# A change to a kernel

A Trainium2 kernel in Tile for eight cores. Each change is traced through the code before it is run; then its result is given, and at the end why.

## The inputs

From the reference program:

~~~python
kernel_name = 'mk_decoder_preln_d1_seqx_r8_5a46d4'
~~~

The reference program's inputs, by name, type and shape, before any split over the cores:

~~~text
x: bfloat16 [32, 128, 128]
ctx_1024: bfloat16 [32, 128, 128]
L0_attn_W_attn: bfloat16 [384, 128]
L0_attn_b_attn: bfloat16 [384]
L0_attn_W_proj: bfloat16 [128, 128]
L0_attn_b_proj: bfloat16 [128]
L0_xattn_Wk: bfloat16 [128, 128]
L0_xattn_Wv: bfloat16 [128, 128]
L0_xattn_bv: bfloat16 [128]
L0_xattn_Wq: bfloat16 [128, 128]
L0_xattn_bq: bfloat16 [128]
L0_xattn_Wo: bfloat16 [128, 128]
L0_xattn_bo: bfloat16 [128]
L0_ffn_router_w: bfloat16 [8, 128]
L0_ffn_w_gate: bfloat16 [8, 128, 256]
L0_ffn_w_up: bfloat16 [8, 128, 256]
L0_ffn_w_down: bfloat16 [8, 256, 128]
L0_ffn_sw_gate: bfloat16 [128, 256]
L0_ffn_sw_up: bfloat16 [128, 256]
L0_ffn_sw_down: bfloat16 [256, 128]
L0_ffn_gate_w: bfloat16 [1, 128]
~~~

## The kernel

This version passes the check below. Lines that stand in the diff are not repeated here, as marked.

~~~python
import numpy as np
import ml_dtypes
from contextlib import ExitStack
import concourse.bass as bass
import concourse.tile as tile
# ... lines 6 to 19 stand in the diff
def _consts():
    d2 = np.arange(0, HD // 2, dtype=np.float32)
    theta = (1.0 / 10000.0 ** (2.0 * d2 / HD)).astype(np.float32)
# ... lines 23 to 49 stand in the diff
        W = es.enter_context(tc.tile_pool(name="work", bufs=2))
        PT = es.enter_context(tc.tile_pool(name="ptile", bufs=3))
        PB = es.enter_context(tc.psum_pool(name="ps_big", bufs=2))
        PM = es.enter_context(tc.psum_pool(name="ps_m", bufs=3))
        PA = es.enter_context(tc.psum_pool(name="ps_acc", bufs=1))
        def load(eng, shape, dt, src, name):
# ... lines 56 to 69 stand in the diff
        wqx = P.tile([128, C + 1], BF, name="wqx")
        nc.sync.dma_start(out=wqx[:, 0:C], in_=ins["L0_xattn_Wq"][:])
        nc.sync.dma_start(out=wqx[:, C:C + 1], in_=ins["L0_xattn_bq"][:].unsqueeze(1))
        wkx = load(nc.sync, [128, C], BF, ins["L0_xattn_Wk"][:], "wkx")
        wvx = load(nc.sync, [128, C], BF, ins["L0_xattn_Wv"][:], "wvx")
        wox = load(nc.sync, [128, C], BF, ins["L0_xattn_Wo"][:], "wox")
        bvx = load(nc.sync, [128, 1], BF, ins["L0_xattn_bv"][:].unsqueeze(1), "bvx")
        borow = load(nc.sync, [1, C], BF, ins["L0_xattn_bo"][:].unsqueeze(0), "borow")
# ... lines 78 to 84 stand in the diff
        nc.sync.dma_start(out=wg[:, 0:8, :], in_=ins["L0_ffn_w_gate"][:].rearrange("e d f -> d e f"))
        nc.sync.dma_start(out=wg[:, 8, :], in_=ins["L0_ffn_sw_gate"][:])
        nc.sync.dma_start(out=wu[:, 0:8, :], in_=ins["L0_ffn_w_up"][:].rearrange("e d f -> d e f"))
# ... lines 88 to 315 stand in the diff
~~~

## The check

Each version is built for the chip and then run in the instruction-level simulator with its race detector on. The run must end, and the outputs must be finite and agree with the reference within bounds. A version can fail by a data race, a semaphore race, a deadlock, NaN or inf, wrong values, a read of memory that it has not written, or a refusal by the build. The simulator fills memory that was never written with NaN and refuses most reads of bytes that still belong to an earlier tile. Tile gives a tile its slot at its first write; tiles of one tag take their slots in the order in which the code first writes them, while other ready work may be reordered; a deadlock over slots is found when the kernel is built.

## Change 1, to the kernel above

~~~diff
--- before.py
+++ after.py
@@ -6,14 +6,19 @@
 from concourse import mybir
 from concourse.kernels.custom_comms.mesh import tile_mesh_allgather_device
 F32 = mybir.dt.float32
+I32 = mybir.dt.int32
 BF = mybir.dt.bfloat16
 FH = mybir.dt.float16
 ALU = mybir.AluOpType
 ACT = mybir.ActivationFunctionType
 AX = mybir.AxisListType
+ENG = mybir.EngineType
 B, T, C, NH, HD, E, F = 4, 128, 128, 16, 8, 8, 256
 G, GB = 2, 2
 GT = GB * T
+SC1 = float(1.0 / np.sqrt(HD))
+SC2 = float(1.0 / np.sqrt(C))
+RD_LO, RD_HI = 1e-30, 1e28
 def input_shard_spec():
     s = (("core_a", "core_b", "hbm"), None, None)
     return {"x": s, "ctx_1024": s}
@@ -23,27 +28,24 @@
     ang = np.einsum("n,d->nd", np.arange(1, T + 1, dtype=np.float32), theta)
     ang = np.concatenate([ang, ang], axis=-1)
     f = (np.cos(ang) + np.sin(ang)).astype(np.float32)
-    frep = np.tile(f.T, (NH, 1))
-    hm = np.zeros((128, 4), np.float32)
+    frep = np.tile(f.T, (NH, 1)).astype(np.float32)
+    perm = np.arange(T).reshape(T // 2, 2).T.reshape(-1)
+    fq = np.zeros((128, 4, T), np.float32)
     for c in range(128):
-        hm[c, (c % 32) // 8] = 1.0
-    eps = np.full((128, 1), 1e-5, np.float32)
-    cf = np.concatenate([frep, hm, eps], axis=1).astype(np.float32)
-    ident = np.eye(128, dtype=np.float32)
-    tri = (np.arange(128)[:, None] <= np.arange(128)[None, :]).astype(np.float32)
-    cb = np.concatenate([ident, tri], axis=1).astype(ml_dtypes.bfloat16)
-    sel = np.zeros((9, 9, 128), np.float32)
-    for e in range(9):
-        sel[e, e, :] = 1.0
-    return cf, cb, ident.astype(np.float16), sel.reshape(9, -1).astype(np.float16)
+        fq[c, (c % 32) // 8] = frep[c, perm]
+    cf = np.concatenate([frep, fq.reshape(128, -1)], axis=1).astype(np.float32)
+    tri = (np.arange(T)[:, None] <= perm[None, :]).astype(np.float32)
+    pm = (np.arange(T)[:, None] == perm[None, :]).astype(np.float32)
+    cb = np.concatenate([pm, tri], axis=1).astype(ml_dtypes.bfloat16)
+    sh = np.roll(np.eye(128, dtype=np.float32), 64, axis=1).astype(np.float16)
+    return cf, cb, sh
 def kernel(tc: tile.TileContext, ins: dict, outs: list) -> None:
     nc = tc.nc
     out = outs[0]
-    cf_np, cb_np, ih_np, sel_np = _consts()
+    cf_np, cb_np, sh_np = _consts()
     cf_d = nc.inline_tensor(cf_np, name="const_f32")
     cb_d = nc.inline_tensor(cb_np, name="const_bf16")
-    ih_d = nc.inline_tensor(ih_np, name="const_idh")
-    sel_d = nc.inline_tensor(sel_np, name="const_sel")
+    sh_d = nc.inline_tensor(sh_np, name="const_shift")
     V, S, PE, GP = nc.vector, nc.scalar, nc.tensor, nc.gpsimd
     with ExitStack() as es:
         P = es.enter_context(tc.tile_pool(name="persist", bufs=1))
@@ -56,14 +58,29 @@
             t = P.tile(shape, dt, name=name)
             eng.dma_start(out=t[:], in_=src)
             return t
+        ones = P.tile([128, 128], BF, name="ones")
+        GP.memset(ones[:], 1.0)
+        ih = P.tile([128, 128], FH, name="ih")
+        ib = P.tile([128, 128], BF, name="ib")
+        for dst in (ib, ih):
+            GP.affine_select(out=dst[:], in_=ones[:], pattern=[[-1, 128]], compare_op=ALU.is_equal, fill=0.0,
+                             base=0, channel_multiplier=1)
+        eps = P.tile([128, 1], F32, name="eps")
+        V.memset(eps[:], 1e-5)
+        vaug = P.tile([128, B, NH, HD + 1], FH, name="vaug")
+        V.memset(vaug[:], 1.0)
+        v2 = P.tile([128, B, C + 1], BF, name="v2")
+        V.memset(v2[:], 1.0)
+        onesb = ones
+        xv = ins["x"][:].rearrange("b t d -> t b d")
+        x_sb = P.tile([128, B, C], BF, name="x_sb")
+        nc.sync.dma_start(out=x_sb[:, 0:2, :], in_=xv[:, 0:2, :])
+        wat = load(nc.scalar, [128, 3, C], BF, ins["L0_attn_W_attn"][:].rearrange("(g c) d -> c g d", g=3), "wat")
         S.preload_act_table_set("natural_log_exp_and_others")
-        xv = ins["x"][:].rearrange("b t d -> t b d")
-        x_sb = [load(nc.sync, [128, GB, C], BF, xv[:, g * GB:(g + 1) * GB, :], f"x{g}") for g in range(G)]
-        ih = load(nc.scalar, [128, C], FH, ih_d[:, :], "ih")
-        wat = load(nc.scalar, [128, 3, C], BF, ins["L0_attn_W_attn"][:].rearrange("(g c) d -> c g d", g=3), "wat")
-        cb = load(nc.sync, [128, 2 * C], BF, cb_d[:, :], "cb")
+        nc.sync.dma_start(out=x_sb[:, 2:4, :], in_=xv[:, 2:4, :])
+        cf = load(nc.scalar, [128, 5 * T], F32, cf_d[:, :], "cf")
         batt = load(nc.sync, [128, 3], BF, ins["L0_attn_b_attn"][:].rearrange("(g c) -> c g", g=3), "batt")
-        cf = load(nc.sync, [128, cf_np.shape[1]], F32, cf_d[:, :], "cf")
+        cb = load(nc.scalar, [128, 2 * C], BF, cb_d[:, :], "cb")
         wpr = load(nc.sync, [128, C], BF, ins["L0_attn_W_proj"][:], "wpr")
         bprow = load(nc.sync, [1, C], BF, ins["L0_attn_b_proj"][:].unsqueeze(0), "bprow")
         ctx_sb = load(nc.sync, [128, B, C], BF, ins["ctx_1024"][:].rearrange("b t d -> t b d"), "ctx_sb")
@@ -78,7 +95,6 @@
         rw = P.tile([9, C], BF, name="rw")
         nc.sync.dma_start(out=rw[0:8, :], in_=ins["L0_ffn_router_w"][:])
         nc.sync.dma_start(out=rw[8:9, :], in_=ins["L0_ffn_gate_w"][:])
-        sel = load(nc.sync, [9, 9 * 128], FH, sel_d[:, :], "sel")
         wg = P.tile([128, 9, F], BF, name="wg")
         wu = P.tile([128, 9, F], BF, name="wu")
         wd = P.tile([128, 9, 2, C], BF, name="wd")
@@ -88,228 +104,288 @@
         nc.sync.dma_start(out=wu[:, 8, :], in_=ins["L0_ffn_sw_up"][:])
         nc.sync.dma_start(out=wd[:, 0:8, :, :], in_=ins["L0_ffn_w_down"][:].rearrange("e (k p) d -> p e k d", p=128))
         nc.sync.dma_start(out=wd[:, 8, :, :], in_=ins["L0_ffn_sw_down"][:].rearrange("(k p) d -> p k d", p=128))
-        ib, tri = cb[:, 0:128], cb[:, 128:256]
-        frep, hm, eps = cf[:, 0:128], cf[:, 128:132], cf[:, 132:133]
-        onesb = P.tile([1, 512], BF, name="onesb")
-        GP.memset(onesb[:], 1.0)
-        vaug = P.tile([128, B, NH, HD + 1], FH, name="vaug")
-        GP.memset(vaug[:], 1.0)
-        v2 = P.tile([128, B, C + 1], BF, name="v2")
-        GP.memset(v2[:], 1.0)
-        def layernorm_T(srcs, g, tag, evac):
-            st = W.tile([128, GB, 6], F32, name="st", tag="st" + tag)
-            mv = W.tile([128, GB, 2], F32, name="mv", tag="mv" + tag)
-            rs = W.tile([128, GB], F32, name="rs", tag="rs" + tag)
-            for b in range(GB):
-                V.bn_stats(out=st[:, b, :], in_=srcs[b])
-                V.bn_aggr(out=mv[:, b, :], in_=st[:, b, :])
-            S.activation(out=rs[:], in_=mv[:, :, 1], func=ACT.Ln, bias=eps)
-            S.activation(out=rs[:], in_=rs[:], func=ACT.Exp, scale=-0.5)
-            xn = W.tile([128, GB, C], FH, name="xn", tag="xn" + tag)
-            tp = PM.tile([128, GB, T], FH, name="tp", tag="m")
-            for b in range(GB):
-                V.tensor_scalar(out=xn[:, b, :], in0=srcs[b], scalar1=mv[:, b, 0:1], scalar2=rs[:, b:b + 1],
-                                op0=ALU.subtract, op1=ALU.mult)
-                PE.transpose(tp[:, b, :], xn[:, b, :], ih[:])
-            xT = P.tile([128, GB, T], FH, name="xT" + tag + str(g))
-            evac(out=xT[:], in_=tp[:])
-            return xT
-        wT_ps = PM.tile([128, 4, C], BF, name="wT_ps", tag="m")
+        shf = load(nc.sync, [128, C], FH, sh_d[:, :], "shf")
+        frep, fq = cf[:, 0:T], cf[:, T:5 * T].rearrange("c (h t) -> c h t", h=4)
+        pmat, tri = cb[:, 0:128], cb[:, 128:256]
+        def norm(src, tag, dst):
+            st = W.tile([128, 6], F32, name="st", tag="st")
+            mv = W.tile([128, 2], F32, name="mv", tag="mv")
+            rs = W.tile([128, 1], F32, name="rs", tag="rs")
+            V.bn_stats(out=st[:], in_=src)
+            V.bn_aggr(out=mv[:], in_=st[:])
+            S.activation(out=rs[:], in_=mv[:, 1:2], func=ACT.Ln, bias=eps[:])
+            r = S.activation(out=rs[:], in_=rs[:], func=ACT.Exp, scale=-0.5)
+            V.tensor_scalar(out=dst, in0=src, scalar1=mv[:, 0:1], scalar2=rs[:], op0=ALU.subtract, op1=ALU.mult)
+            return r
+        def transp(dst, src, ev):
+            tp = PM.tile([128, T], FH, name="tp", tag="m")
+            PE.transpose(tp[:], src, ih[:])
+            ev(out=dst, in_=tp[:])
+        wT_ps = PM.tile([128, 3, C], BF, name="wT_ps", tag="m")
         wT = P.tile([128, 4, C], BF, name="wT")
         for i in range(3):
-            PE.transpose(wT_ps[:, i, :], wat[:, i, :], ib)
-        PE.transpose(wT_ps[:, 3, :], wpr[:], ib)
-        S.copy(out=wT[:], in_=wT_ps[:])
+            PE.transpose(wT_ps[:, i, :], wat[:, i, :], ib[:])
+        S.copy(out=wT[:, 0:3, :], in_=wT_ps[:])
         qm, kT = [], []
-        for g in range(G):
-            xT = layernorm_T([x_sb[g][:, b, :] for b in range(GB)], g, "a", V.tensor_copy)
-            ps = PM.tile([128, 2, GB, T], F32, name="qk_ps", tag="m")
-            for i in range(2):
-                PE.matmul(ps[:, i], lhsT=wT[:, i, :], rhs=xT[:], start=True, stop=True)
-            vps = PM.tile([128, GB, C], F32, name="vps", tag="m")
-            for b in range(GB):
-                PE.matmul(vps[:, b, :], lhsT=xT[:, b, :], rhs=wT[:, 2, :], start=True, stop=True)
-            qT = W.tile([128, GB, T], FH, name="qT", tag="qT")
-            kt = P.tile([128, GB, T], FH, name=f"kT{g}")
-            for i, dst in ((0, qT), (1, kt)):
-                V.scalar_tensor_tensor(out=dst[:], in0=ps[:, i], scalar=batt[:, i:i + 1],
-                                       in1=frep.unsqueeze(1).to_broadcast([128, GB, T]), op0=ALU.add, op1=ALU.mult)
-            q4 = P.tile([128, 4, GB, T], FH, name=f"qm{g}")
-            for h in range(4):
-                if h % 2 == 0:
-                    V.tensor_scalar(out=q4[:, h], in0=qT[:], scalar1=hm[:, h:h + 1], scalar2=None, op0=ALU.mult)
-                else:
-                    GP.tensor_scalar(out=q4[:, h], in0=qT[:], scalar1=hm[:, h:h + 1], scalar2=None, op0=ALU.mult)
-            S.copy(out=vaug[:, g * GB:(g + 1) * GB, :, 0:HD], in_=vps[:].rearrange("k b (h d) -> k b h d", h=NH))
+        def qkv(b):
+            xn = W.tile([128, C], FH, name="xn1", tag="xn1")
+            norm(x_sb[:, b, :], "a", xn[:])
+            xT = W.tile([128, T], FH, name="xT1", tag="xT1")
+            transp(xT[:], xn[:], V.tensor_copy)
+            ps = PM.tile([128, 3, T], F32, name="qkv_ps", tag="m")
+            PE.matmul(ps[:, 1], lhsT=wT[:, 1, :], rhs=xT[:], start=True, stop=True)
+            PE.matmul(ps[:, 0], lhsT=wT[:, 0, :], rhs=xT[:].rearrange("c (p j) -> c j p", j=2), start=True, stop=True)
+            PE.matmul(ps[:, 2], lhsT=xT[:], rhs=wT[:, 2, :], start=True, stop=True)
+            kt = P.tile([128, T], FH, name=f"kT{b}")
+            q4 = P.tile([128, 4, T], FH, name=f"qm{b}")
+            V.scalar_tensor_tensor(out=kt[:], in0=ps[:, 1], scalar=batt[:, 1:2], in1=frep, op0=ALU.add, op1=ALU.mult)
+            V.scalar_tensor_tensor(out=q4[:], in0=ps[:, 0].unsqueeze(1).to_broadcast([128, 4, T]), scalar=batt[:, 0:1], in1=fq,
+                                   op0=ALU.add, op1=ALU.mult)
+            S.copy(out=vaug[:, b, :, 0:HD], in_=ps[:, 2].rearrange("k (h d) -> k h d", h=NH))
             qm.append(q4)
             kT.append(kt)
-        ypss = []
-        for g in range(G):
-            yps = PA.tile([128, GB, NH, 16], F32, name="yps", tag="y")
-            ypss.append(yps)
+        def attn(b, yv):
+            for half in range(2):
+                sps = PB.tile([128, 2, 512], F32, name="sps", tag="big")
+                for jj in range(2):
+                    j = half * 2 + jj
+                    PE.matmul(sps[:, jj, :], lhsT=kT[b][32 * j:32 * j + 32, :], rhs=qm[b][32 * j:32 * j + 32, :, :], start=True, stop=True)
+                pt = PT.tile([128, 8, T], BF, name="pt", tag="pt")
+                S.activation(out=pt[:], in_=sps[:], func=ACT.Exp, scale=SC1)
+                pm = PT.tile([128, 8, T], BF, name="pm", tag="pm")
+                if half == 0:
+                    GP.affine_select(out=pm[:].rearrange("k h (j p) -> k h j p", j=2), in_=pt[:].rearrange("k h (j p) -> k h j p", j=2),
+                                     pattern=[[0, 8], [1, 2], [2, T // 2]], compare_op=ALU.is_ge, fill=0.0, base=0, channel_multiplier=-1)
+                else:
+                    V.tensor_tensor(out=pm[:], in0=pt[:], in1=tri.unsqueeze(1).to_broadcast([128, 8, T]), op=ALU.mult)
+                for hh in range(8):
+                    h = half * 8 + hh
+                    PE.matmul(yv[:, h, 0:HD + 1], lhsT=pm[:, hh, :], rhs=vaug[:, b, h, :], start=True, stop=True)
+        def attn_exact(b, yv):
+            tps = PM.tile([128, T], BF, name="tps", tag="m")
+            PE.transpose(tps[:], tri, ib[:])
+            neg = W.tile([128, T], F32, name="neg", tag="neg")
+            V.tensor_scalar(out=neg[:], in0=tps[:], scalar1=-1.0, scalar2=1e30, op0=ALU.add, op1=ALU.mult)
+            for half in range(2):
+                sps = PB.tile([128, 2, 4, T], F32, name="spx", tag="big")
+                for jj in range(2):
+                    j = half * 2 + jj
+                    for h in range(4):
+                        PE.matmul(sps[:, jj, h, :], lhsT=qm[b][32 * j:32 * j + 32, h, :], rhs=kT[b][32 * j:32 * j + 32, :], start=True, stop=True)
+                sm = W.tile([128, 8, T], F32, name="sm", tag="sm", bufs=1)
+                V.tensor_tensor(out=sm[:], in0=sps[:].rearrange("q j h k -> q (j h) k"), in1=neg[:].unsqueeze(1).to_broadcast([128, 8, T]), op=ALU.add)
+                mxx = W.tile([128, 8], F32, name="mxx", tag="mxx")
+                V.tensor_reduce(out=mxx[:], in_=sm[:], axis=AX.X, op=ALU.max)
+                V.tensor_tensor(out=sm[:], in0=sm[:], in1=mxx[:].unsqueeze(2).to_broadcast([128, 8, T]), op=ALU.subtract)
+                pt = PT.tile([128, 8, T], BF, name="ptx", tag="pt")
+                S.activation(out=pt[:], in_=sm[:], func=ACT.Exp, scale=SC1)
+                tpx = PM.tile([128, 8, T], BF, name="tpx", tag="m")
+                for hh in range(8):
+                    PE.transpose(tpx[:, hh, :], pt[:, hh, :], ib[:])
+                pm = PT.tile([128, 8, T], BF, name="pmx", tag="pm")
+                V.tensor_copy(out=pm[:], in_=tpx[:])
+                for hh in range(8):
+                    h = half * 8 + hh
+                    PE.matmul(yv[:, h, 0:HD + 1], lhsT=pm[:, hh, :], rhs=vaug[:, b, h, :], start=True, stop=True)
+        cc = {}
+        def proj_prep():
+            wps = PM.tile([128, 2, C], BF, name="wps", tag="m")
+            PE.transpose(wps[:, 0, :], wpr[:], ib[:])
+            V.tensor_copy(out=wT[:, 3, :], in_=wps[:, 0, :])
+            bps = PM.tile([1, 512], F32, name="bps", tag="m")
+            PE.matmul(bps[:, 0:C], lhsT=batt[:, 2:3], rhs=wT[:, 3, :], start=True, stop=False)
+            PE.matmul(bps[:, 0:C], lhsT=onesb[0:1, 0:1], rhs=bprow[:], start=False, stop=True)
+            bp4 = P.tile([1, C], BF, name="bp4")
+            V.tensor_copy(out=bp4[:], in_=bps[:, 0:C])
+            cc["bp4"] = bp4
+        def ctx_prep():
+            ctp = PM.tile([128, B + 1, T], BF, name="ctp", tag="m")
+            for b in range(B):
+                PE.transpose(ctp[:, b, :], ctx_sb[:, b, :], ib[:])
+            PE.transpose(ctp[:, B, :], wox[:], ib[:])
+            ctxT = P.tile([128, B + 1, T], BF, name="ctxT")
+            V.tensor_copy(out=ctxT[:], in_=ctp[:])
+            woT = ctxT[:, B, :]
+            mps = PM.tile([128, 512], F32, name="mps", tag="m")
+            PE.matmul(mps[:, 0:C + 1], lhsT=wkx[:], rhs=wqx[:], start=True, stop=True)
+            PE.matmul(mps[:, C + 1:2 * C + 1], lhsT=wvx[:], rhs=woT, start=True, stop=True)
+            mb = P.tile([128, 2 * C + 1], BF, name="mb")
+            V.tensor_copy(out=mb[:], in_=mps[:, 0:2 * C + 1])
+            b2s = PM.tile([1, 512], F32, name="b2s", tag="m")
+            PE.matmul(b2s[:, 0:C], lhsT=bvx[:], rhs=woT, start=True, stop=False)
+            PE.matmul(b2s[:, 0:C], lhsT=onesb[0:1, 0:1], rhs=borow[:], start=False, stop=True)
+            bo4 = P.tile([1, B, C], BF, name="bo4")
+            V.tensor_copy(out=bo4[:], in_=b2s[:, 0:C].unsqueeze(1).to_broadcast([1, B, C]))
+            kps = PM.tile([128, B, T], F32, name="kps", tag="m")
+            PE.matmul(kps[:], lhsT=mb[:, 0:C], rhs=ctxT[:, 0:B, :], start=True, stop=True)
+            kpT = P.tile([128, B, T], FH, name="kpT")
+            V.tensor_copy(out=kpT[:], in_=kps[:])
+            v2ps = PM.tile([128, B, C], F32, name="v2ps", tag="m")
+            for b in range(B):
+                PE.matmul(v2ps[:, b, :], lhsT=ctxT[:, b, :], rhs=mb[:, C + 1:2 * C + 1], start=(b == 0), stop=False, skip_group_check=True)
+            PE.matmul(v2ps[:], lhsT=onesb[0:1, 0:T], rhs=bo4[:], start=False, stop=True, skip_group_check=True)
+            V.tensor_copy(out=v2[:, :, 0:C], in_=v2ps[:])
+            bkps = PM.tile([128, 512], F32, name="bkps", tag="m")
+            for b in range(B):
+                PE.matmul(bkps[:, b:b + 1], lhsT=ctxT[:, b, :], rhs=mb[:, C:C + 1], start=True, stop=True)
+            bk = P.tile([128, B], F32, name="bk")
+            V.tensor_scalar(out=bk[:], in0=bkps[:, 0:B], scalar1=SC2, scalar2=None, op0=ALU.mult)
+            rwp = PM.tile([128, 16], BF, name="rwp", tag="m")
+            PE.transpose(rwp[:, 0:9], rw[:], ib[0:9, 0:9])
+            rwT = P.tile([128, 9], BF, name="rwT")
+            V.tensor_copy(out=rwT[:], in_=rwp[:, 0:9])
+            cc.update(ctxT=ctxT, mb=mb, kpT=kpT, bk=bk, rwT=rwT)
+        x2 = [P.tile([128, C], F32, name=f"x2_{b}") for b in range(B)]
+        x2h = [P.tile([128, C], FH, name=f"x2h_{b}") for b in range(B)]
+        xn3 = [P.tile([128, C], FH, name=f"xn3_{b}") for b in range(B)]
+        n3T = [P.tile([128, GB, T], FH, name=f"n3T_{g}") for g in range(G)]
+        D = [P.tile([128, 9, T], FH, name=f"D_{b}") for b in range(B)]
+        rds = [P.tile([128, GB, NH + 1], F32, name=f"rds_{g}") for g in range(G)]
+        last_exp = [None]
+        def chain(b, yv, exact=False):
+            g, gb = b // GB, b % GB
+            y = W.tile([128, NH, HD], FH, name="y", tag="y")
+            rd = W.tile([128, NH], F32, name="rd", tag="rd") if exact else rds[g][:, gb, 0:NH]
+            V.reciprocal(out=rd[:], in_=yv[:, :, HD])
+            V.tensor_tensor(out=y[:], in0=yv[:, :, 0:HD], in1=rd[:].unsqueeze(2).to_broadcast([128, NH, HD]), op=ALU.mult)
+            x1p = PM.tile([128, C], F32, name="x1p", tag="m")
+            PE.matmul(x1p[:], lhsT=pmat, rhs=x_sb[:, b, :], start=True, stop=False)
+            PE.matmul(x1p[:], lhsT=onesb[0:1, 0:T], rhs=cc["bp4"][:], start=False, stop=False)
+            yT = W.tile([128, T], FH, name="yT", tag="yT")
+            transp(yT[:], y[:].rearrange("q h d -> q (h d)"), V.tensor_copy)
+            PE.matmul(x1p[:], lhsT=yT[:], rhs=wT[:, 3, :], start=False, stop=True)
+            x1 = W.tile([128, C], F32, name="x1", tag="x1")
+            xn2 = W.tile([128, C], FH, name="xn2", tag="xn2")
+            norm(x1p[:], "b", xn2[:])
+            S.copy(out=x1[:], in_=x1p[:])
+            n2T = W.tile([128, T], FH, name="n2T", tag="n2T")
+            transp(n2T[:], xn2[:], V.tensor_copy)
+            s2 = PM.tile([128, T], F32, name="s2", tag="m")
+            p2 = W.tile([128, T], BF, name="p2", tag="p2")
+            if not exact:
+                PE.matmul(s2[:], lhsT=cc["kpT"][:, b, :], rhs=n2T[:], start=True, stop=True)
+                S.activation(out=p2[:], in_=s2[:], func=ACT.Exp, bias=cc["bk"][:, b:b + 1], scale=SC2)
+            else:
+                PE.matmul(s2[:], lhsT=n2T[:], rhs=cc["kpT"][:, b, :], start=True, stop=False)
+                PE.matmul(s2[:], lhsT=cc["mb"][:, C:C + 1].to_broadcast([128, T]), rhs=cc["ctxT"][:, b, :], start=False, stop=True)
+                m2 = W.tile([128, 1], F32, name="m2", tag="m2")
+                V.tensor_reduce(out=m2[:], in_=s2[:], axis=AX.X, op=ALU.max)
+                V.tensor_scalar(out=m2[:], in0=m2[:], scalar1=-SC2, scalar2=None, op0=ALU.mult)
+                pq = W.tile([128, T], BF, name="pq", tag="pq")
+                S.activation(out=pq[:], in_=s2[:], func=ACT.Exp, bias=m2[:], scale=SC2)
+                pqT = PM.tile([128, T], BF, name="pqT", tag="m")
+                PE.transpose(pqT[:], pq[:], ib[:])
+                V.tensor_copy(out=p2[:], in_=pqT[:])
+            o2 = PM.tile([128, C + 1], F32, name="o2", tag="m")
+            PE.matmul(o2[:], lhsT=p2[:], rhs=v2[:, b, :], start=True, stop=True)
+            rd2 = W.tile([128, 1], F32, name="rd2", tag="rd2") if exact else rds[g][:, gb, NH:NH + 1]
+            V.reciprocal(out=rd2[:], in_=o2[:, C:C + 1])
+            V.scalar_tensor_tensor(out=x2[b][:], in0=o2[:, 0:C], scalar=rd2[:], in1=x1[:], op0=ALU.mult, op1=ALU.add)
+            norm(x2[b][:], "c", xn3[b][:])
+            GP.tensor_copy(out=x2h[b][:], in_=x2[b][:])
+            transp(n3T[g][:, gb, :], xn3[b][:], V.tensor_copy)
+            lg = PM.tile([128, 16], F32, name="lg", tag="m")
+            PE.matmul(lg[:, 0:9], lhsT=n3T[g][:, gb, :], rhs=cc["rwT"][:], start=True, stop=True)
+            mx = W.tile([128, 8], F32, name="mx", tag="mx")
+            V.max(out=mx[:], in_=lg[:, 0:8])
+            z = W.tile([128, 9], F32, name="z", tag="z")
+            V.tensor_scalar(out=z[:, 0:8], in0=lg[:, 0:8], scalar1=mx[:, 0:1], scalar2=None, op0=ALU.subtract)
+            V.tensor_scalar(out=z[:, 8:9], in0=lg[:, 8:9], scalar1=-1.0, scalar2=None, op0=ALU.mult)
+            ez = W.tile([128, 9], F32, name="ez", tag="ez")
+            r = S.activation(out=ez[:], in_=z[:], func=ACT.Exp)
+            keep = W.tile([128, 8], F32, name="keep", tag="keep")
+            V.scalar_tensor_tensor(out=keep[:], in0=lg[:, 0:8], scalar=mx[:, 1:2], in1=ez[:, 0:8], op0=ALU.is_ge, op1=ALU.mult)
+            dn = W.tile([128, 2], F32, name="dn", tag="dn")
+            V.tensor_reduce(out=dn[:, 0:1], in_=ez[:, 0:8], axis=AX.X, op=ALU.add)
+            V.tensor_scalar(out=dn[:, 1:2], in0=ez[:, 8:9], scalar1=1.0, scalar2=None, op0=ALU.add)
+            rdn = W.tile([128, 2], F32, name="rdn", tag="rdn")
+            V.reciprocal(out=rdn[:], in_=dn[:])
+            cw = W.tile([128, 9], FH, name="cw", tag="cw")
+            V.tensor_scalar(out=cw[:, 0:8], in0=keep[:], scalar1=rdn[:, 0:1], scalar2=None, op0=ALU.mult)
+            V.tensor_copy(out=cw[:, 8:9], in_=rdn[:, 1:2])
+            for lo, hi in ((0, 2), (2, 9)):
+                GP.affine_select(out=D[b][:, lo:hi, :], in_=cw[:, lo:hi].unsqueeze(2).to_broadcast([128, hi - lo, T]), pattern=[[0, hi - lo], [-1, T]],
+                                 compare_op=ALU.is_equal, fill=0.0, base=0, channel_multiplier=1)
+            last_exp[0] = r
+        def ffn(g, acc, first_silu=None):
             for b in range(GB):
-                for half in range(2):
-                    sps = PB.tile([128, 2, 512], F32, name="sps", tag="big")
-                    for jj in range(2):
-                        j = half * 2 + jj
-                        PE.matmul(sps[:, jj, :], lhsT=kT[g][32 * j:32 * j + 32, b, :],
-                                  rhs=qm[g][32 * j:32 * j + 32, :, b, :], start=True, stop=True)
-                    pt = PT.tile([128, 8, T], BF, name="pt", tag="pt")
-                    S.activation(out=pt[:], in_=sps[:], func=ACT.Exp, scale=float(1.0 / np.sqrt(HD)))
-                    pm = PT.tile([128, 8, T], BF, name="pm", tag="pm")
-                    if half == 0:
-                        GP.affine_select(out=pm[:], in_=pt[:], pattern=[[0, 8], [1, T]], compare_op=ALU.is_ge,
-                                         fill=0.0, base=0, channel_multiplier=-1)
-                    else:
-                        V.tensor_tensor(out=pm[:], in0=pt[:], in1=tri.unsqueeze(1).to_broadcast([128, 8, T]), op=ALU.mult)
-                    for hh in range(8):
-                        h = half * 8 + hh
-                        PE.matmul(yps[:, b, h, 0:HD + 1], lhsT=pm[:, hh, :], rhs=vaug[:, g * GB + b, h, :], start=True, stop=True)
-            if g == 0:
-                bps = PM.tile([1, 512], F32, name="bps", tag="m")
-                PE.matmul(bps[:, 0:C], lhsT=batt[:, 2:3], rhs=wT[:, 3, :], start=True, stop=False)
-                PE.matmul(bps[:, 0:C], lhsT=onesb[:, 0:1], rhs=bprow[:], start=False, stop=True)
-                bp4 = P.tile([1, GB, C], BF, name="bp4")
-                V.tensor_copy(out=bp4[:], in_=bps[:, 0:C].unsqueeze(1).to_broadcast([1, GB, C]))
-                ctp = PM.tile([128, B + 1, T], BF, name="ctp", tag="m")
-                for b in range(B):
-                    PE.transpose(ctp[:, b, :], ctx_sb[:, b, :], ib)
-                PE.transpose(ctp[:, B, :], wox[:], ib)
-                ctxT = P.tile([128, B + 1, T], BF, name="ctxT")
-                V.tensor_copy(out=ctxT[:], in_=ctp[:])
-                woT = ctxT[:, B, :]
-                mps = PM.tile([128, 512], F32, name="mps", tag="m")
-                PE.matmul(mps[:, 0:C + 1], lhsT=wkx[:], rhs=wqx[:], start=True, stop=True)
-                PE.matmul(mps[:, C + 1:2 * C + 1], lhsT=wvx[:], rhs=woT, start=True, stop=True)
-                mb = P.tile([128, 2 * C + 1], BF, name="mb")
-                V.tensor_copy(out=mb[:], in_=mps[:, 0:2 * C + 1])
-                b2s = PM.tile([1, 512], F32, name="b2s", tag="m")
-                PE.matmul(b2s[:, 0:C], lhsT=bvx[:], rhs=woT, start=True, stop=False)
-                PE.matmul(b2s[:, 0:C], lhsT=onesb[:, 0:1], rhs=borow[:], start=False, stop=True)
-                bo4 = P.tile([1, B, C], BF, name="bo4")
-                V.tensor_copy(out=bo4[:], in_=b2s[:, 0:C].unsqueeze(1).to_broadcast([1, B, C]))
-                kps = PM.tile([128, B, T], F32, name="kps", tag="m")
-                PE.matmul(kps[:], lhsT=mb[:, 0:C], rhs=ctxT[:, 0:B, :], start=True, stop=True)
-                kpT = P.tile([128, B, T], FH, name="kpT")
-                V.tensor_copy(out=kpT[:], in_=kps[:])
-                v2ps = PM.tile([128, B, C], F32, name="v2ps", tag="m")
-                for b in range(B):
-                    PE.matmul(v2ps[:, b, :], lhsT=ctxT[:, b, :], rhs=mb[:, C + 1:2 * C + 1], start=(b == 0), stop=False, skip_group_check=True)
-                PE.matmul(v2ps[:], lhsT=onesb[:, 0:T], rhs=bo4[:], start=False, stop=True, skip_group_check=True)
-                V.tensor_copy(out=v2[:, :, 0:C], in_=v2ps[:])
-                bkps = PM.tile([128, 512], F32, name="bkps", tag="m")
-                for b in range(B):
-                    PE.matmul(bkps[:, b:b + 1], lhsT=ctxT[:, b, :], rhs=mb[:, C:C + 1], start=True, stop=True)
-                bk = P.tile([128, B], F32, name="bk")
-                V.tensor_scalar(out=bk[:], in0=bkps[:, 0:B], scalar1=float(1.0 / np.sqrt(C)), scalar2=None, op0=ALU.mult)
-                rwp = PM.tile([128, 16], BF, name="rwp", tag="m")
-                PE.transpose(rwp[:, 0:9], rw[:], ib[0:9, 0:9])
-                rwT = P.tile([128, 9], BF, name="rwT")
-                V.tensor_copy(out=rwT[:], in_=rwp[:, 0:9])
-        x2s, x3T, cwTs = [], [], []
-        for g in range(G):
-            yps = ypss[g]
-            rden = W.tile([128, GB, NH], F32, name="rden", tag="rden")
-            V.reciprocal(out=rden[:], in_=yps[:, :, :, HD])
-            y = W.tile([128, GB * NH, HD], FH, name="y", tag="y")
-            V.tensor_tensor(out=y[:], in0=yps[:].rearrange("q b h e -> q (b h) e")[:, :, 0:HD],
-                            in1=rden[:].rearrange("q b h -> q (b h)").unsqueeze(2).to_broadcast([128, GB * NH, HD]), op=ALU.mult)
-            x1p = PM.tile([128, GB, C], F32, name="x1p", tag="m")
-            for b in range(GB):
-                PE.matmul(x1p[:, b, :], lhsT=ib, rhs=x_sb[g][:, b, :], start=(b == 0), stop=False, skip_group_check=True)
-                PE.matmul(x1p[:, b, :], lhsT=onesb[:, 0:T], rhs=bp4[:, b, :], start=False, stop=False, skip_group_check=True)
-            ytp = PM.tile([128, GB, T], FH, name="ytp", tag="m")
-            y2 = y[:].rearrange("q (b h) d -> q b (h d)", b=GB)
-            for b in range(GB):
-                PE.transpose(ytp[:, b, :], y2[:, b, :], ih[:])
-            yT = W.tile([128, GB, T], FH, name="yT", tag="yT")
-            V.tensor_copy(out=yT[:], in_=ytp[:])
-            for b in range(GB):
-                PE.matmul(x1p[:, b, :], lhsT=yT[:, b, :], rhs=wT[:, 3, :], start=False, stop=True, skip_group_check=True)
-            x1 = W.tile([128, GB, C], F32, name="x1", tag="x1")
-            S.copy(out=x1[:], in_=x1p[:])
-            n2T = layernorm_T([x1p[:, b, :] for b in range(GB)], g, "b", V.tensor_copy)
-            s2 = PM.tile([128, GB, T], F32, name="s2", tag="m")
-            p2 = W.tile([128, GB, T], BF, name="p2", tag="p2")
-            o2 = PM.tile([128, GB, 256], F32, name="o2", tag="m")
-            for b in range(GB):
-                bb = g * GB + b
-                PE.matmul(s2[:, b, :], lhsT=kpT[:, bb, :], rhs=n2T[:, b, :], start=True, stop=True)
-            for b in range(GB):
-                bb = g * GB + b
-                S.activation(out=p2[:, b, :], in_=s2[:, b, :], func=ACT.Exp, bias=bk[:, bb:bb + 1], scale=float(1.0 / np.sqrt(C)))
-                PE.matmul(o2[:, b, 0:C + 1], lhsT=p2[:, b, :], rhs=v2[:, bb, :], start=True, stop=True)
-            rd2 = W.tile([128, GB], F32, name="rd2", tag="rd2")
-            V.reciprocal(out=rd2[:], in_=o2[:, :, C])
-            x2 = P.tile([128, GB, C], F32, name=f"x2{g}")
-            for b in range(GB):
-                V.scalar_tensor_tensor(out=x2[:, b, :], in0=o2[:, b, 0:C], scalar=rd2[:, b:b + 1], in1=x1[:, b, :], op0=ALU.mult, op1=ALU.add)
-            n3T = layernorm_T([x2[:, b, :] for b in range(GB)], g, "c", V.tensor_copy)
-            lgp = PM.tile([128, GB, 16], F32, name="lgp", tag="m")
-            for b in range(GB):
-                PE.matmul(lgp[:, b, 0:9], lhsT=n3T[:, b, :], rhs=rwT[:], start=True, stop=True)
-            lg = W.tile([128, GB, 9], F32, name="lg", tag="lg")
-            V.tensor_copy(out=lg[:], in_=lgp[:, :, 0:9])
-            mx = W.tile([128, GB, 8], F32, name="mx", tag="mx")
-            for b in range(GB):
-                V.max(out=mx[:, b, :], in_=lg[:, b, 0:8])
-            z = W.tile([128, GB, 9], F32, name="z", tag="z")
-            V.tensor_tensor(out=z[:, :, 0:8], in0=lg[:, :, 0:8], in1=mx[:, :, 0:1].to_broadcast([128, GB, 8]), op=ALU.subtract)
-            V.tensor_scalar(out=z[:, :, 8:9], in0=lg[:, :, 8:9], scalar1=-1.0, scalar2=None, op0=ALU.mult)
-            ez = W.tile([128, GB, 9], F32, name="ez", tag="ez")
-            S.activation(out=ez[:], in_=z[:], func=ACT.Exp)
-            keep = W.tile([128, GB, 8], F32, name="keep", tag="keep")
-            V.tensor_tensor(out=keep[:], in0=lg[:, :, 0:8], in1=mx[:, :, 1:2].to_broadcast([128, GB, 8]), op=ALU.is_ge)
-            dn = W.tile([128, GB, 2], F32, name="dn", tag="dn")
-            V.tensor_reduce(out=dn[:, :, 0], in_=ez[:, :, 0:8], axis=AX.X, op=ALU.add)
-            V.tensor_scalar(out=dn[:, :, 1:2], in0=ez[:, :, 8:9], scalar1=1.0, scalar2=None, op0=ALU.add)
-            rdn = W.tile([128, GB, 2], F32, name="rdn", tag="rdn")
-            V.reciprocal(out=rdn[:], in_=dn[:])
-            V.tensor_tensor(out=keep[:], in0=keep[:], in1=ez[:, :, 0:8], op=ALU.mult)
-            cw = W.tile([128, GB, 9], FH, name="cw", tag="cw")
-            V.tensor_tensor(out=cw[:, :, 0:8], in0=keep[:], in1=rdn[:, :, 0:1].to_broadcast([128, GB, 8]), op=ALU.mult)
-            V.tensor_copy(out=cw[:, :, 8:9], in_=rdn[:, :, 1:2])
-            cwp = PM.tile([9, GB, T], FH, name="cwp", tag="m")
-            for b in range(GB):
-                PE.transpose(cwp[:, b, :], cw[:, b, :], ih[:])
-            cwT = W.tile([9, GB, T], FH, name="cwT", tag="cwT")
-            V.tensor_copy(out=cwT[:], in_=cwp[:])
-            x2s.append(x2)
-            x3T.append(n3T)
-            cwTs.append(cwT)
-        for g in range(G):
-            acc = PA.tile([128, GB, C], F32, name="acc", tag="y")
-            n3T, cwT = x3T[g], cwTs[g]
+                for j in range(2):
+                    h = slice(64 * j, 64 * j + 64)
+                    PE.matmul(acc[:, j, :], lhsT=(ih if b == j else shf)[h, :], rhs=x2h[g * GB + b][h, :],
+                              start=(b == 0 and j == 0), stop=False, skip_group_check=True)
             for e0 in range(0, 9, 2):
                 ne = min(2, 9 - e0)
                 gp = PB.tile([128, 2, 2, GT], F32, name="gp", tag="big")
                 for i in range(ne):
                     for k in range(2):
-                        PE.matmul(gp[:, i, k, :], lhsT=wg[:, e0 + i, k * 128:(k + 1) * 128], rhs=n3T[:], start=True, stop=True)
+                        PE.matmul(gp[:, i, k, :], lhsT=wg[:, e0 + i, k * 128:(k + 1) * 128], rhs=n3T[g][:].rearrange("c b (j p) -> c j b p", j=2), start=True, stop=True)
                 sg = W.tile([128, 2, 2, GT], BF, name="sg", tag="sg", bufs=3)
-                S.activation(out=sg[:, 0:ne], in_=gp[:, 0:ne], func=ACT.Silu)
-                bc = PM.tile([128, 2, GB, T], F32, name="bc", tag="m")
-                for i in range(ne):
-                    PE.matmul(bc[:, i], lhsT=sel[:, (e0 + i) * 128:(e0 + i + 1) * 128], rhs=cwT[:], start=True, stop=True)
+                r = S.activation(out=sg[:, 0:ne], in_=gp[:, 0:ne], func=ACT.Silu)
+                if first_silu is not None:
+                    first_silu.append(r)
+                xps = PM.tile([128, 2, GB, T], F32, name="xps", tag="m")
+                for b in range(GB):
+                    PE.matmul(xps[:, 0:ne, b, :], lhsT=xn3[g * GB + b][:], rhs=D[g * GB + b][:, e0:e0 + ne, :], start=True, stop=True)
                 xc = W.tile([128, 2, GT], FH, name="xc", tag="xc", bufs=3)
-                V.tensor_tensor(out=xc[:, 0:ne], in0=bc[:, 0:ne].rearrange("p e b t -> p e (b t)"),
-                                in1=n3T[:].rearrange("p b t -> p (b t)").unsqueeze(1).to_broadcast([128, ne, GT]), op=ALU.mult)
+                S.copy(out=xc[:, 0:ne], in_=xps[:, 0:ne].rearrange("p e b t -> p e (b t)"))
                 for i in range(ne):
                     e = e0 + i
                     up = PM.tile([128, 2, GT], F32, name="up", tag="m")
                     for k in range(2):
-                        PE.matmul(up[:, k, :], lhsT=wu[:, e, k * 128:(k + 1) * 128], rhs=xc[:, i, :], start=True, stop=True)
+                        PE.matmul(up[:, k, :], lhsT=wu[:, e, k * 128:(k + 1) * 128], rhs=xc[:, i, :].rearrange("c (b j p) -> c j b p", b=GB, j=2), start=True, stop=True)
                     hT = W.tile([128, 2, GT], BF, name="hT", tag="hT", bufs=3)
                     V.tensor_tensor(out=hT[:], in0=up[:], in1=sg[:, i], op=ALU.mult)
-                    for b in range(GB):
+                    for j in range(2):
                         for k in range(2):
-                            PE.matmul(acc[:, b, :], lhsT=hT[:, k, b * T:(b + 1) * T], rhs=wd[:, e, k, :],
-                                      start=(e == 0 and b == 0 and k == 0), stop=(e == 8 and k == 1), skip_group_check=True)
-            mine = P.tile([128, GT], BF, name=f"mine{g}")
-            V.tensor_tensor(out=mine[:].rearrange("p (b c) -> p b c", b=GB), in0=acc[:], in1=x2s[g][:], op=ALU.add)
+                            PE.matmul(acc[:, j, :], lhsT=hT[:, k, 128 * j:128 * j + 128], rhs=wd[:, e, k, :], start=False, stop=(e == 8 and k == 1), skip_group_check=True)
+        def flag(g):
+            n = GB * (NH + 1)
+            dv = rds[g][:].rearrange("p b n -> p (b n)")
+            ok = W.tile([128, n], F32, name="ok", tag="ok")
+            V.tensor_scalar(out=ok[:], in0=dv, scalar1=RD_LO, scalar2=None, op0=ALU.is_ge)
+            okb = W.tile([128, n], BF, name="okb", tag="okb")
+            V.scalar_tensor_tensor(out=okb[:], in0=dv, scalar=RD_HI, in1=ok[:], op0=ALU.is_le, op1=ALU.mult)
+            cnt = PM.tile([1, n], F32, name="cnt", tag="m")
+            PE.matmul(cnt[:], lhsT=ones[:, 0:1], rhs=okb[:], start=True, stop=True)
+            tot = W.tile([1, 1], F32, name="tot", tag="tot")
+            V.tensor_reduce(out=tot[:], in_=cnt[:], axis=AX.X, op=ALU.add)
+            fl = P.tile([1, 1], I32, name=f"fl{g}")
+            V.tensor_scalar(out=fl[:], in0=tot[:], scalar1=float(128 * n) - 0.5, scalar2=None, op0=ALU.is_lt)
+            return nc.values_load(fl[:], min_val=0, max_val=1, engines=[ENG.PE, ENG.Activation, ENG.DVE, ENG.Pool])
+        yall = PA.tile([128, 2, NH, 16], F32, name="yall", tag="y")
+        qkv(0)
+        qkv(1)
+        attn(0, yall[:, 0])
+        qkv(2)
+        proj_prep()
+        attn(1, yall[:, 1])
+        qkv(3)
+        ctx_prep()
+        chain(0, yall[:, 0])
+        attn(2, yall[:, 0])
+        chain(1, yall[:, 1])
+        attn(3, yall[:, 1])
+        chain(2, yall[:, 0])
+        chain(3, yall[:, 1])
+        silus = []
+        for g in range(G):
+            fv = flag(g)
+            acc = PA.tile([128, 2, C], F32, name="acc", tag="y")
+            ffn(g, acc, silus if g == 0 else None)
+            if g == 0:
+                for r in silus:
+                    tc.add_manual_dep(r.ins, last_exp[0].ins.name, mybir.DependencyInfo(mybir.DependencyClass.NoSync, mybir.DependencyReason.DATA), reason="table order")
+            with tc.If(fv > 0):
+                for b in range(g * GB, g * GB + GB):
+                    yx = PM.tile([128, NH, 16], F32, name="yx", tag="m")
+                    attn_exact(b, yx)
+                    chain(b, yx, exact=True)
+                ffn(g, acc)
+            mine = P.tile([128, 2, C], BF, name=f"mine{g}")
+            V.tensor_copy(out=mine[:, 0, :], in_=acc[:, 0, :])
+            S.copy(out=mine[:, 1, :], in_=acc[:, 1, :])
             every = P.tile([128, 8, GT], BF, name=f"every{g}")
-            tile_mesh_allgather_device(tc, every[:], mine[:], "R p f -> S p R f", replica_groups=[list(range(8))])
-            ov = out[:].rearrange("(r b) t d -> b t r d", r=8)
-            ev = every[:].rearrange("p r (b d) -> p b r d", b=GB)
-            for b in range(GB):
-                (nc.sync if b == 0 else nc.scalar).dma_start(out=ov[g * GB + b], in_=ev[:, b])
+            tile_mesh_allgather_device(tc, every[:], mine[:].rearrange("p j d -> p (j d)"), "R p f -> S p R f", replica_groups=[list(range(8))])
+            ov = out[:].rearrange("(r g b) t d -> g r (b t d)", r=8, g=G)[g].rearrange("r (p f) -> p r f", p=128)
+            for i, eng in enumerate((nc.sync, nc.scalar)):
+                eng.dma_start(out=ov[:, 4 * i:4 * i + 4, :], in_=every[:, 4 * i:4 * i + 4, :])
~~~

### Trace

1. The hunks, in order.
   - Constants: `hm`, `sel`, the identity and `frep`-only tables give way to `fq`, `pm`, a permuted `tri` and a shift matrix.
   - Setup: `ones`, `ih`, `ib`, `eps` are built on chip. `x_sb` becomes one tile, and `cf` is [128, 640] F32.
   - Body: `qkv`, `attn`, `chain` run per batch. One `yall` PSUM tile serves tag "y".
   - `ffn` seeds `acc` with the residual through PE. `flag` and `tc.If` add an exact path.
   - Output: the order is permuted, and two DMAs store per group.

2. New names: who writes them first? `GP.memset(ones[:], 1.0)` precedes both `affine_select` calls. These keep the value where p - i == 0, which is the identity. `cf` is cut as `cf[:, 0:T]` and `cf[:, T:5 * T]`, and `_consts` packs 128 + 512 columns. `shf` is loaded before `ffn`. `wT[:, 3, :]` is written by `proj_prep` before `chain(0)`. `cc` is filled by `proj_prep` and `ctx_prep`, both ahead of `chain(0)`. No read lacks a writer here.

3. Is the permutation consistent? `perm` is [0, 2, ..., 126, 1, 3, ...], so column j*64+p is token 2p+j.
   - The q matmul reads `xT` as "c (p j) -> c j p", the same order.
   - `affine_select` with pattern [[0, 8], [1, 2], [2, 64]] and multiplier -1 gives 2p+j-k >= 0. `tri` states the same comparison.
   - `pmat` moves x to the same rows, since `pm[t, col]` is 1 where t == perm[col].
   The residual and attention rows agree.

4. PSUM space. `sps`, `gp`, `spx` take 4 KiB each, two banks, times two slots: 4 banks. Tag "m" has at most 2 KiB, three slots: 3 banks; `tpx` is 8*128*2 = 2048 B and `xps` is 2*2*128*4 = 2048 B. `yall` is 2*16*16*4 = 2048 B: 1 bank. The total is 8, which fits exactly.

5. Can the three "m" slots lock? In `chain`, `x1p` is held while the `yT` and `n2T` `tp` tiles pass; `S.copy(out=x1[:], in_=x1p[:])` then ends it before `s2` needs more than the remaining slots. In `attn_exact`, first writes go `tps`, `tpx`, `yx`, `tpx`; the fourth takes the slot of `tps`, which `neg` has already read. In `ffn`, `xps` ends at its copy, and each `up` at its multiply. `acc` waits for the release of `yall`, whose last readers are early in `chain(3)`; those do not wait on `acc`. No cycle follows.

6. Does `attn(2, yall[:, 0])` overwrite what `chain(0)` reads? The reads `V.reciprocal(out=rd[:], in_=yv[:, :, HD])` and the following multiply are traced earlier on the same tile, so Tile orders the write after them. PE on half 1 against DVE on half 0 shares a bank between two engines, a pairing Tile serializes. All `yv` matmuls are single groups, so a start that clears the bank's bits loses no sum.

7. Row tiles in `attn`: K=32 at partitions 32j. Half 0 writes j=0 into `sps[:, 0]` and j=1 into `sps[:, 1]`, 2 KiB apart, hence separate banks. Half 1 uses the next slot. `attn_exact` likewise keeps one row tile per bank. These are apart.

8. The seed of `acc` in `ffn`:
   `h = slice(64 * j, 64 * j + 64)` and
   `PE.matmul(acc[:, j, :], lhsT=(ih if b == j else shf)[h, :], rhs=x2h[g * GB + b][h, :],`.
   - Arithmetic: row k = 64j+p goes to partition 64b+p. For b == j this is the identity, otherwise a shift by 64, which `np.roll(..., 64, axis=1)` provides.
   - Bits: `start` only for b=0, j=0 clears the bank. The first write to `acc[:, 1]` finds clear bits and overwrites, and b=1 adds. The values are right if the writes land in order.

9. Do these writes land one at a time? `acc` is [128, 2, 128] F32 = 1 KiB, so `acc[:, 0, :]` and `acc[:, 1, :]` share one bank.
   - Trip b=0, j=0 uses SBUF partitions 0-63, row groups 0 and 1, output partitions 0-127.
   - Trip b=0, j=1 uses partitions 64-127, row groups 2 and 3, the same output partitions.
   - Trips b=1, j=0 and b=1, j=1 repeat that pair, now accumulating.
   The Trainium skill's PSUM page says different row tiles may not access one PSUM bank at once and that software must synchronise them. It reports that two such TensorE writes raise a collision, at four or more fp32 columns. Here there are 128 columns.
   The TensorE page has matmuls in distinct row groups running concurrently, starts about 4 ns apart, and the row groups here are disjoint. In-order completion does not stop same-cycle access. Between two TensorE instructions Tile gives queue order only, which does not suffice across row tiles. No instruction stands between j=0 and j=1, and no semaphore can come from another engine. This is a PSUM bank conflict on both groups.

10. Do accumulating K=1 matmuls have the same trouble? `x1p` mixes K=128 with `onesb[0:1, 0:T]` at partition 0. The K=128 operand covers every row group, so the groups overlap and the tiles are not disjoint. `bps`, `b2s`, `v2ps` are alike. Only the seed pairs disjoint row tiles in one bank.

11. The rest of `ffn`. `n3T`, `xc` and hence `hT` are ordered (j, b, p), so `hT[:, k, 128 * j:128 * j + 128]` gives partitions 64b+p, matching step 8. `xps` is `xn3` times a diagonal `D`, which is the scaled transpose. The last trip has e0=8, ne=1, and every slice uses `0:ne`.

12. Output: p*256 + j*128 + d with p = 64b+pp equals b*16384 + (2pp+j)*128 + d, so `ov` matches `every`.

13. The exact path: `values_load` names PE, Activation, DVE and Pool, and the block issues nothing on SP. Denominators include the diagonal key, so the flag should be 0 for ordinary inputs. `to_broadcast` on a stationary operand has step 0, inside the step range the Trainium skill gives for fast weight load. How `add_manual_dep` orients its edge is not visible; either way the Silu inputs do not need `last_exp[0]`, so no cycle follows.

14. Weighing: layouts, slots and writers close. What stands is the seed of `acc`: two disjoint 64-row tiles writing one bank back to back with nothing between them, on every schedule. The forecast is a PSUM bank conflict, counted as a data race. The remaining doubt is whether the simulator's detector models row tiles of one engine; if it does not, the version would likely pass.

Verdict before the run: it fails with a data race (chance of passing: 42 in 100).

### Result

The version failed with a data race.

~~~text
concourse.bass_interp.WorkerRaceCondition: Worker process crashed during simulation: 1 (exit code 1), 2 (exit code 1), 3 (exit code 1), 4 (exit code 1), 5 (exit code 1), 6 (exit code 1), 7 (exit code 1), 8 (exit code 1)
Worker 1 raised bass_rust.PsumBankConflict: PSUM bank conflict (core 0): PE WRITE(acc_743) and the earlier PE WRITE(acc_743) both use PSUM bank 7, partitions 0-31, and nothing orders them: the earlier instruction is PE instruction #272 and engine PE is only synchronized with PE instructions through #268. PSUM collision: two Tensor Engine matmuls from different row tiles (stationary operands at SBUF partitions 0 and 64, tiling mode 64x128) write the same PSUM bank quadrant (partitions 0-127 and 0-127) without ordering. The PE array runs different row tiles of one tiling mode concurrently; on tr [cut]
Prior Instruction I-744 :  PE Matmult wait:S[Pool_88]>=8 out=[dt.float32@acc_743_set:[[256, 128], [1, 128]]] in=[dt.float16@x2h_0_179_set:[[128, 64], [1, 128]], dt.float16@ih_114_set:[[128, 64], [1, 128]]] start_tensor_calc=True stop_tensor_calc=False tile_size=(64, 128) tile_position=(0, 0) ldweights=False  layer=timed_kernel
Current Instruction I-745 :  PE Matmult out=[dt.float32@acc_743_set+128:[[256, 128], [1, 128]]] in=[dt.float16@x2h_0_179_set+8192:[[128, 64], [1, 128]], dt.float16@shf_167_set+8192:[[128, 64], [1, 128]]] start_tensor_calc=False stop_tensor_calc=False tile_size=(64, 128) tile_position=(64, 0) ldweights=False  layer=timed_kernel
Prior Instruction Traceback:
File "kernel.py", line 374, in kernel
ffn(g, acc, silus if g == 0 else None)
File "kernel.py", line 314, in ffn
PE.matmul(acc[:, j, :], lhsT=(ih if b == j else shf)[h, :], rhs=x2h[g * GB + b][h, :],
~~~

## Trying a fix

Step 9 found this: I-744 and I-745 are its j=0 and j=1 seeds, SBUF partitions 0 and 64, `acc_743`, bank 7, PE #272 against #268; the message is cut. Every seed must use one row tile: K=128 with identity columns, splitting output partitions instead, makes `shf` unnecessary.

~~~diff
--- before.py
+++ after.py
@@ -38,13 +38,11 @@
     pm = (np.arange(T)[:, None] == perm[None, :]).astype(np.float32)
     cb = np.concatenate([pm, tri], axis=1).astype(ml_dtypes.bfloat16)
-    sh = np.roll(np.eye(128, dtype=np.float32), 64, axis=1).astype(np.float16)
-    return cf, cb, sh
+    return cf, cb
 def kernel(tc: tile.TileContext, ins: dict, outs: list) -> None:
     nc = tc.nc
     out = outs[0]
-    cf_np, cb_np, sh_np = _consts()
+    cf_np, cb_np = _consts()
     cf_d = nc.inline_tensor(cf_np, name="const_f32")
     cb_d = nc.inline_tensor(cb_np, name="const_bf16")
-    sh_d = nc.inline_tensor(sh_np, name="const_shift")
     V, S, PE, GP = nc.vector, nc.scalar, nc.tensor, nc.gpsimd
     with ExitStack() as es:
@@ -105,5 +103,4 @@
         nc.sync.dma_start(out=wd[:, 0:8, :, :], in_=ins["L0_ffn_w_down"][:].rearrange("e (k p) d -> p e k d", p=128))
         nc.sync.dma_start(out=wd[:, 8, :, :], in_=ins["L0_ffn_sw_down"][:].rearrange("(k p) d -> p k d", p=128))
-        shf = load(nc.sync, [128, C], FH, sh_d[:, :], "shf")
         frep, fq = cf[:, 0:T], cf[:, T:5 * T].rearrange("c (h t) -> c h t", h=4)
         pmat, tri = cb[:, 0:128], cb[:, 128:256]
@@ -311,7 +308,6 @@
             for b in range(GB):
                 for j in range(2):
-                    h = slice(64 * j, 64 * j + 64)
-                    PE.matmul(acc[:, j, :], lhsT=(ih if b == j else shf)[h, :], rhs=x2h[g * GB + b][h, :],
-                              start=(b == 0 and j == 0), stop=False, skip_group_check=True)
+                    PE.matmul(acc[64 * b:64 * b + 64, j, :], lhsT=ih[:, 64 * j:64 * j + 64], rhs=x2h[g * GB + b][:],
+                              start=(j == 0), stop=False, skip_group_check=True)
             for e0 in range(0, 9, 2):
                 ne = min(2, 9 - e0)
~~~

All four seeds now start at SBUF partition 0 and use all rows, so no two row tiles meet in the bank. Output halves 0-63 and 64-127 are disjoint quadrants; `start` at j=0 clears each half once, and j=1 overwrites clear columns. Each row still lands at partition 64b+p. PSUM space is unchanged. The remaining risks are inference of the 64-column tile and a fault later in `ffn`, the gather or the output, which the first run never reached. Chance of passing: 85 in 100.

The patched version passed the check.

The pass confirms that the seeds no longer meet as different row tiles; the patched version was not run on a chip. It cures the fault, giving up the K=64 row tiles and the shift constant, while the residual still goes through PE. "Every seed must use one row tile" is too strong: separate banks for the halves would also do, though step 4 counts all eight as taken. The removal of `shf` was not tested alone.

## Why change 1 failed

The Trainium skill's PSUM page decides it: software must keep different row tiles from writing one bank together. Tile does not do so here, since it adds nothing to queue order between two TensorE accesses to one tile. Before the change every matmul into `acc` had K=128, and VectorE added the residual afterwards with `in1=x2s[g][:]`. A chip would be harmed too: that page records error 1004 at this width.

The trace in hindsight. The forecast was right, and step 9 decided it.

Step 5 misplaces one line: it has `x1p` held while the `n2T` tile passes and ended by the copy afterwards, but in the code `S.copy(out=x1[:], in_=x1p[:])` stands before `transp(n2T[:], xn2[:], V.tensor_copy)`. Its conclusion that no cycle follows is unaffected, as the pass of the patched version bears out.

Step 11 gives `n3T` and `xc` the order (j, b, p). That is the order in which the matmuls read them through `rearrange`; both tiles are stored with the batch first. Its result for `hT` stands.

Step 13 guesses at ordinary inputs for the flag and leaves the edge direction of `add_manual_dep` open; the pass does not show whether the exact arm ran. The first result settles step 14's doubt: the detector does model row tiles of one engine.

To carry over. When a change slices a matmul's contraction to part of the 128 partitions, check whether neighbouring matmuls on other row groups, in the same tiling mode, write the same PSUM bank and quadrants; queue order on PE does not separate them.
